# Second-group attention start-up: masking of two score banks moved from Vector to Scalar and GpSimd, with the first FFN slots reordered around it

A Trainium2 kernel in raw Bass, reviewed for correctness before it was run.

## The reference

~~~python
import numpy as np
import jax
import jax.numpy as jnp
def _softmax(x, axis=-1):
    return jax.nn.softmax(x, axis=axis)
def _gelu(x):
    return jax.nn.gelu(x, approximate=True)
def _silu(x):
    return jax.nn.silu(x)
def _sigmoid(x):
    return jax.nn.sigmoid(x)
def _layernorm(x, axis=-1, eps=1e-05):
    m = jnp.mean(x, axis=axis, keepdims=True)
    v = jnp.var(x, axis=axis, keepdims=True)
    return (x - m) / jnp.sqrt(v + eps)
def _scatter_add(tgt, idx, src, axis=0):
    return tgt.at[idx].add(src)
def _segment_sum(src, seg, n):
    return jax.ops.segment_sum(src, seg, n)
kernel_name = 'mk_seq_postln_d1_jaxref_r8_98189b'
def setup_inputs(seed: int=0):
    np.random.seed(seed)
    _w = jnp.asarray
    def _L0_attn_setup():
        import jax, jax.numpy as jnp
        import numpy as np
        B, S, DIM, H = (2, 256, 128, 16)
        D = DIM // H
        def _xavier(key, shape):
            a = float(np.sqrt(6.0 / (shape[0] + shape[1])))
            return jax.random.uniform(key, shape, minval=-a, maxval=a, dtype=jnp.float32)
        def _split_heads(t):
            b, s, _ = t.shape
            return t.reshape(b, s, H, D).transpose(0, 2, 1, 3).reshape(b * H, s, D)
        key = jax.random.key(seed)
        ks = jax.random.split(key, 8)
        x = jax.random.normal(ks[0], (B, S, DIM), dtype=jnp.float32)
        Wq = _xavier(ks[1], (DIM, DIM))
        Wk = _xavier(ks[2], (DIM, DIM))
        Wv = _xavier(ks[3], (DIM, DIM))
        Wo = _xavier(ks[4], (DIM, DIM))
        bq = jax.random.normal(ks[5], (DIM,), dtype=jnp.float32) * 0.02
        bk = jax.random.normal(ks[6], (DIM,), dtype=jnp.float32) * 0.02
        bv = jax.random.normal(ks[7], (DIM,), dtype=jnp.float32) * 0.02
        bo = jnp.zeros((DIM,), dtype=jnp.float32)
        return {'x': x, 'Wq': Wq, 'bq': bq, 'Wk': Wk, 'bk': bk, 'Wv': Wv, 'bv': bv, 'Wo': Wo, 'bo': bo}
    _L0_attn_in = _L0_attn_setup()
    def _L0_ffn_setup():
        import jax, jax.numpy as jnp
        import numpy as np
        N_EXPERTS = 32
        TOP_K = 8
        N_GROUP = 4
        TOPK_GROUP = 2
        ROUTED_SCALING = 2.5
        def _gate(x, gate_w, gate_bias):
            T, E = (x.shape[0], gate_w.shape[0])
            logits = jnp.einsum('th,eh->te', x, gate_w)
            scores = jax.nn.sigmoid(logits)
            scores_choice = scores + gate_bias[None, :]
            grp = scores_choice.reshape(T, N_GROUP, E // N_GROUP)
            top2, _ = jax.lax.top_k(grp, 2)
            group_scores = top2.sum(-1)
            _, grp_idx = jax.lax.top_k(group_scores, TOPK_GROUP)
            group_mask = jax.nn.one_hot(grp_idx, N_GROUP, dtype=scores.dtype).sum(1)
            expert_mask = jnp.repeat(group_mask, E // N_GROUP, axis=1)
            masked = jnp.where(expert_mask > 0, scores_choice, 0.0)
            _, topk_idx = jax.lax.top_k(masked, TOP_K)
            topk_w = jnp.take_along_axis(scores, topk_idx, axis=1)
            topk_w = topk_w / (topk_w.sum(-1, keepdims=True) + 1e-20)
            topk_w = topk_w * ROUTED_SCALING
            return (topk_idx, topk_w)
        def _mlp(x, wg, wu, wd):
            return jnp.einsum('...i,hi->...h', jax.nn.silu(jnp.einsum('...h,ih->...i', x, wg)) * jnp.einsum('...h,ih->...i', x, wu), wd)
        key = jax.random.key(seed)
        ks = jax.random.split(key, 9)
        B, S, H, I = (2, 64, 128, 64)
        w = 0.02
        return {'hidden_states': jax.random.normal(ks[0], (B, S, H), jnp.float32), 'gate_w': jax.random.normal(ks[1], (N_EXPERTS, H), jnp.float32) * w, 'gate_bias': jax.random.normal(ks[2], (N_EXPERTS,), jnp.float32) * w, 'expert_gate': jax.random.normal(ks[3], (N_EXPERTS, I, H), jnp.float32) * w, 'expert_up': jax.random.normal(ks[4], (N_EXPERTS, I, H), jnp.float32) * w, 'expert_down': jax.random.normal(ks[5], (N_EXPERTS, H, I), jnp.float32) * w, 'shared_gate': jax.random.normal(ks[6], (2 * I, H), jnp.float32) * w, 'shared_up': jax.random.normal(ks[7], (2 * I, H), jnp.float32) * w, 'shared_down': jax.random.normal(ks[8], (H, 2 * I), jnp.float32) * w}
    _L0_ffn_in = _L0_ffn_setup()
    _d = {'L0_attn_x': _L0_attn_in['x'], 'L0_attn_Wq': _L0_attn_in['Wq'], 'L0_attn_bq': _L0_attn_in['bq'], 'L0_attn_Wk': _L0_attn_in['Wk'], 'L0_attn_bk': _L0_attn_in['bk'], 'L0_attn_Wv': _L0_attn_in['Wv'], 'L0_attn_bv': _L0_attn_in['bv'], 'L0_attn_Wo': _L0_attn_in['Wo'], 'L0_attn_bo': _L0_attn_in['bo'], 'L0_ffn_gate_w': _L0_ffn_in['gate_w'], 'L0_ffn_gate_bias': _L0_ffn_in['gate_bias'], 'L0_ffn_expert_gate': _L0_ffn_in['expert_gate'], 'L0_ffn_expert_up': _L0_ffn_in['expert_up'], 'L0_ffn_expert_down': _L0_ffn_in['expert_down'], 'L0_ffn_shared_gate': _L0_ffn_in['shared_gate'], 'L0_ffn_shared_up': _L0_ffn_in['shared_up'], 'L0_ffn_shared_down': _L0_ffn_in['shared_down']}
    _x0 = _d['L0_attn_x']
    _d['L0_attn_x'] = jax.random.normal(jax.random.fold_in(jax.random.key(seed), 1), (16, 256, 128), dtype=_x0.dtype)
    del _x0
    return _d
def reference(L0_attn_x, L0_attn_Wq, L0_attn_bq, L0_attn_Wk, L0_attn_bk, L0_attn_Wv, L0_attn_bv, L0_attn_Wo, L0_attn_bo, L0_ffn_gate_w, L0_ffn_gate_bias, L0_ffn_expert_gate, L0_ffn_expert_up, L0_ffn_expert_down, L0_ffn_shared_gate, L0_ffn_shared_up, L0_ffn_shared_down):
    def _L0_attn_ref(x, Wq, bq, Wk, bk, Wv, bv, Wo, bo):
        import jax, jax.numpy as jnp
        import numpy as np
        B, S, DIM, H = (2, 256, 128, 16)
        D = DIM // H
        def _xavier(key, shape):
            a = float(np.sqrt(6.0 / (shape[0] + shape[1])))
            return jax.random.uniform(key, shape, minval=-a, maxval=a, dtype=jnp.float32)
        def _split_heads(t):
            b, s, _ = t.shape
            return t.reshape(b, s, H, D).transpose(0, 2, 1, 3).reshape(b * H, s, D)
        b, s, _ = x.shape
        q = _split_heads(x @ Wq.T + bq)
        k = _split_heads(x @ Wk.T + bk)
        v = _split_heads(x @ Wv.T + bv)
        q = jnp.exp(q)
        k = jnp.exp(k)
        kv = jnp.cumsum(k[:, :, :, None] * v[:, :, None, :], axis=1)
        k1 = jnp.cumsum(k, axis=1)
        num = jnp.einsum('zsD,zsDd->zsd', q, kv)
        den = jnp.sum(q * k1, axis=-1, keepdims=True)
        out = num / den
        out = out.reshape(b, H, s, D).transpose(0, 2, 1, 3).reshape(b, s, DIM)
        return out @ Wo.T + bo
    def _L0_ffn_ref(hidden_states, gate_w, gate_bias, expert_gate, expert_up, expert_down, shared_gate, shared_up, shared_down):
        import jax, jax.numpy as jnp
        import numpy as np
        N_EXPERTS = 32
        TOP_K = 8
        N_GROUP = 4
        TOPK_GROUP = 2
        ROUTED_SCALING = 2.5
        def _gate(x, gate_w, gate_bias):
            T, E = (x.shape[0], gate_w.shape[0])
            logits = jnp.einsum('th,eh->te', x, gate_w)
            scores = jax.nn.sigmoid(logits)
            scores_choice = scores + gate_bias[None, :]
            grp = scores_choice.reshape(T, N_GROUP, E // N_GROUP)
            top2, _ = jax.lax.top_k(grp, 2)
            group_scores = top2.sum(-1)
            _, grp_idx = jax.lax.top_k(group_scores, TOPK_GROUP)
            group_mask = jax.nn.one_hot(grp_idx, N_GROUP, dtype=scores.dtype).sum(1)
            expert_mask = jnp.repeat(group_mask, E // N_GROUP, axis=1)
            masked = jnp.where(expert_mask > 0, scores_choice, 0.0)
            _, topk_idx = jax.lax.top_k(masked, TOP_K)
            topk_w = jnp.take_along_axis(scores, topk_idx, axis=1)
            topk_w = topk_w / (topk_w.sum(-1, keepdims=True) + 1e-20)
            topk_w = topk_w * ROUTED_SCALING
            return (topk_idx, topk_w)
        def _mlp(x, wg, wu, wd):
            return jnp.einsum('...i,hi->...h', jax.nn.silu(jnp.einsum('...h,ih->...i', x, wg)) * jnp.einsum('...h,ih->...i', x, wu), wd)
        orig_shape = hidden_states.shape
        H = orig_shape[-1]
        residuals = hidden_states
        x = hidden_states.reshape(-1, H)
        topk_idx, topk_w = _gate(x, gate_w, gate_bias)
        g = jnp.einsum('th,eih->eti', x, expert_gate)
        u = jnp.einsum('th,eih->eti', x, expert_up)
        outs = jnp.einsum('eti,ehi->eth', jax.nn.silu(g) * u, expert_down)
        outs_t = jnp.transpose(outs, (1, 0, 2))
        gathered = jnp.take_along_axis(outs_t, topk_idx[:, :, None], axis=1)
        final = (gathered * topk_w[:, :, None]).sum(1)
        shared = _mlp(residuals, shared_gate, shared_up, shared_down)
        return final.reshape(orig_shape) + shared
    x = L0_attn_x
    x = _layernorm(x + _L0_attn_ref(x, L0_attn_Wq, L0_attn_bq, L0_attn_Wk, L0_attn_bk, L0_attn_Wv, L0_attn_bv, L0_attn_Wo, L0_attn_bo), axis=-1)
    x = _layernorm(x + _L0_ffn_ref(x, L0_ffn_gate_w, L0_ffn_gate_bias, L0_ffn_expert_gate, L0_ffn_expert_up, L0_ffn_expert_down, L0_ffn_shared_gate, L0_ffn_shared_up, L0_ffn_shared_down), axis=-1)
    return x
_drawn_inputs = setup_inputs
def setup_inputs(seed=0):
    import zlib
    import numpy as np
    out = dict(_drawn_inputs(seed))
    spreads = {'L0_attn_bo': (0.0, 0.1)}
    factors = {'L0_attn_bq': 8.0,
     'L0_attn_bk': 8.0,
     'L0_attn_bv': 2.929,
     'L0_ffn_gate_w': 8.0,
     'L0_ffn_gate_bias': 8.0,
     'L0_ffn_expert_gate': 8.0,
     'L0_ffn_expert_up': 8.0,
     'L0_ffn_expert_down': 8.0,
     'L0_ffn_shared_gate': 8.0,
     'L0_ffn_shared_up': 8.0,
     'L0_ffn_shared_down': 8.0}
    for name, (base, spread) in spreads.items():
        noise = np.random.default_rng([zlib.crc32(name.encode()), seed]).standard_normal(out[name].shape)
        drawn = base * np.exp(spread * noise) if base else spread * noise
        out[name] = jnp.asarray(drawn.astype(out[name].dtype))
    for name, factor in factors.items():
        out[name] = (out[name] * factor).astype(out[name].dtype)
    return out
~~~

## The kernel before

This version passed the check below.

Parts that the change does not touch are left out, as marked.

~~~python
import concourse.bass as bass
from concourse import mybir
from contextlib import ExitStack
TOKENS, DIM = 4096, 128
SEQ, HEADS, HEAD_DIM = 256, 16, 8
EXPERTS, INTER = 32, 64
EXPERT_GROUPS, TOP_K, TOP_GROUPS = 4, 8, 2
ROUTED_SCALING = 2.5
LN_EPS = 1e-5
GROUP = 512
GROUPS = TOKENS // GROUP
TILES = GROUP // 128
SEQS = GROUP // SEQ
CHUNK = 64
CHUNKS = SEQ // CHUNK
QUADS = HEADS // 4
BLOCKS = EXPERTS * INTER // 128 + 1
ROUTED = BLOCKS - 1
PIECES = 4
PIECE = ROUTED // PIECES
SLOTS = BLOCKS
LAG = 4
RING = 4
EARLY_BLOCKS = 9
EARLY_COLS, LATE_COLS = slice(0, 128 * EARLY_BLOCKS), slice(128 * EARLY_BLOCKS, 128 * BLOCKS)
WARM = {"x1": 6, "x1T": 2, "up": 1, "weight": 4, "den": 3, "between": 2}
HALVES = (slice(0, GROUP // 2), slice(GROUP // 2, GROUP))
OUT_SLOTS = (7, 8)
FIRST_BLOCKS = (slice(0, 1), slice(1, 2), slice(2, 4))
POOL_LOWS = (9, 10, 11)
VECTOR_LOWS = BLOCKS - len(POOL_LOWS)
CONST_COLS = {"ident": 128, "block": 128, "tri": 64, "ones": 32, "lower": 16, "head": 4, "spread": 256}
def attention_moe_kernel(nc, xT_d, x_d, attn_w_d, attn_cols_d, bo_d, gate_bias_d,
                         up_d, down_d, const_d, out_d):
    F32, F32R = mybir.dt.float32, mybir.dt.float32r
    ALU = mybir.AluOpType
    ACT = mybir.ActivationFunctionType
    AX = mybir.AxisListType
    ctx = ExitStack()
    with ctx:
        def sb(name, shape, dt=F32):
            return ctx.enter_context(nc.sbuf_tensor(name, shape, dt))
        def sem(name):
            return ctx.enter_context(nc.semaphore(name))
        const = sb("const", [128, sum(CONST_COLS.values())])
        at, views = 0, {}
        for name, n in CONST_COLS.items():
            views[name] = const[:, at:at + n]
            at += n
        ident, block_mask, tri = views["ident"], views["block"], views["tri"]
        head_ones, lower, in_quad, spread = views["ones"], views["lower"], views["head"], views["spread"]
        attn_w = sb("attn_w", [128, 4 * DIM + EXPERTS])
# ... lines 53 to 90 left out
        NE = TILES * EXPERTS
        NG = TILES * EXPERT_GROUPS
# ... lines 93 to 114 left out
        weight_d = nc.dram_tensor("weight_d", (2, EXPERTS, GROUP), F32).ap()
        banks = [ctx.enter_context(nc.psum_tensor(f"bank{i}", [128, 512], F32)) for i in range(8)]
# ... lines 117 to 120 left out
        o_bank = banks[7]
        seq_banks = (o_bank, work_bank)
        def score_bank(m, i):
            return (mid_banks + up_banks + [y_bank] + mid_banks)[i] if m == 0 else ([o_bank, work_bank] + mid_banks)[i % QUADS]
        def spread_banks(m):
            return (work_bank, y_bank) if m == 0 else mid_banks
        resid = mid_banks[0][:, :].rearrange("p (a c) -> p a c", a=TILES)
        route = mid_banks[0]
        exp_neg, score = route[:, 0:NE], route[:, NE:2 * NE]
        ahead = route[:, 2 * NE:3 * NE].rearrange("p (k t h) -> p k t h", t=2, h=EXPERT_GROUPS)
        group_score = route[:, 3 * NE:3 * NE + NG]
        group_rank = route[:, 3 * NE + NG:3 * NE + 2 * NG]
        weight_sum = route[:, 3 * NE + 2 * NG:3 * NE + 2 * NG + TILES]
        apart, const_loaded, zeroed, w_attn_loaded = (sem(n) for n in ("apart", "const_loaded", "zeroed", "w_attn_loaded"))
        gate_loaded, up_loaded, down_loaded, gate_split, up_split, down_split, setup_chain = (
            sem(n) for n in ("gate_loaded", "up_loaded", "down_loaded", "gate_split", "up_split", "down_split", "setup_chain"))
        bias_mm, bias_done, xT_loaded, q_proj = (sem(n) for n in ("bias_mm", "bias_done", "xT_loaded", "q_proj"))
        wqk_split, xT_hi_done, xT_lo_done = (sem(n) for n in ("wqk_split", "xT_hi_done", "xT_lo_done"))
        q_exp, k_proj, k_exp, q_masked, first_masked = (
            sem(n) for n in ("q_exp", "k_proj", "k_exp", "q_masked", "first_masked"))
        v_proj, v_copied, v_spread, kT_turned = (sem(n) for n in ("v_proj", "v_copied", "v_spread", "kT_turned"))
        kT_copied, kv_ready, kv_odd_ready, kv_copied, k_scanned = (
            sem(n) for n in ("kT_copied", "kv_ready", "kv_odd_ready", "kv_copied", "k_scanned"))
        qk_sum_done, scores_ready, probs_done, o_ready = (sem(n) for n in ("qk_sum_done", "scores_ready", "probs_done", "o_ready"))
        den_ready, den_copied, inv_done, inv_turned = (sem(n) for n in ("den_ready", "den_copied", "inv_done", "inv_turned"))
        inv_copied, attn_done, proj_ready, x_tok_loaded = (sem(n) for n in ("inv_copied", "attn_done", "proj_ready", "x_tok_loaded"))
        x_bias_done, resid_done, ln_chain, var1_done = (sem(n) for n in ("x_bias_done", "resid_done", "ln_chain", "var1_done"))
        rstd1_done, x1_done, x1_turned, x1T_copied = (sem(n) for n in ("rstd1_done", "x1_done", "x1_turned", "x1T_copied"))
        x1_hi_done, x1_lo_done, gate_ready, gate_exp, exp_turned = (
            sem(n) for n in ("x1_hi_done", "x1_lo_done", "gate_ready", "gate_exp", "exp_turned"))
        route_chain, weight_done, weight_turned, weightT_copied = (sem(n) for n in ("route_chain", "weight_done", "weight_turned", "weightT_copied"))
        weight_written, g_ready, u_ready, silu_done = (sem(n) for n in ("weight_written", "g_ready", "u_ready", "silu_done"))
        gated_done, hidden_done, down_done, y_copied = (sem(n) for n in ("gated_done", "hidden_done", "down_done", "y_copied"))
        hidden_hi_done, hidden_lo_done, pool_lo_done = (sem(n) for n in ("hidden_hi_done", "hidden_lo_done", "pool_lo_done"))
        y_turned, resid2_done, ln2_chain, var2_done = (sem(n) for n in ("y_turned", "resid2_done", "ln2_chain", "var2_done"))
        rstd2_done, neg_mean2_done, shift2_done = (sem(n) for n in ("rstd2_done", "neg_mean2_done", "shift2_done"))
        out_done, out_stored, last_done = (sem(n) for n in ("out_done", "out_stored", "last_done"))
        last_hidden_done = sem("last_hidden_done")
        wide_loaded = [sem(f"wide_loaded{p}") for p in range(PIECES)]
        first_loaded = [sem(f"first_loaded{i}") for i in range(len(FIRST_BLOCKS))]
        def loads_of(p, groups):
            return 32 * (groups - 1 if p == 0 and groups > 0 else groups)
        def reached(count):
            return max(count, 0)
        def vector_lows(n):
            return n + 1 - sum(i <= n for i in POOL_LOWS)
        def ready_blocks(n, g):
            if g == 0 and n in (1, 2, 3):
                return ((), (0,), (1, 2))[n - 1]
            return (n - 1,) if n >= 1 else ()
        def block_at(n, g):
            return n if g < GROUPS - 1 else (n + 1) % BLOCKS
        def turned_at(m):
            return 9 if m < GROUPS - 1 else 8
        def weights_at(m):
            return 14 if m < GROUPS - 1 else 15
        def place(n, g):
            return (BLOCKS * g + n) % RING
        def schedule(slot):
            def steps(g, *slots, ffn=False, mid=False, front=False, tail=False):
                for n in slots:
                    slot(n, g, g % 2, ffn=ffn, mid=mid, front=front, tail=tail)
            steps(-2, *range(5, SLOTS), front=True)
            steps(-1, *range(7), mid=True)
            steps(-1, 5, 10, front=True)
            steps(-1, *range(7, 14), mid=True)
            steps(-1, 11, 12, 13, front=True)
            steps(0, 0, ffn=True)
            steps(-1, 14, front=True)
            steps(0, 1, ffn=True)
            steps(-1, 14, 16, mid=True)
            steps(0, 2, ffn=True)
            steps(-1, 15, 16, front=True)
            steps(0, 0, 1, 2, mid=True)
            steps(0, *range(3, SLOTS), ffn=True, mid=True, front=True)
            for g in range(1, GROUPS + 1):
                steps(g, *range(SLOTS), ffn=g < GROUPS, mid=g < GROUPS - 1, front=g < GROUPS - 2, tail=True)
        block = ctx.enter_context(nc.Block())
        @block.sync
        def _(sp):
            sp.dma_start(attn_w[:, :], attn_w_d).then_inc(w_attn_loaded, 16)
            sp.dma_start(attn_cols[:, :], attn_cols_d).then_inc(w_attn_loaded, 16)
            def slot(n, g, u, ffn, mid, front, tail):
                m, f = g + 1, g + 2
                if front and f > 0 and n == 5:
                    at = f * GROUP
                    sp.wait_ge(v_proj, reached(SEQS * f))
                    sp.sem_inc(apart, 1)
                    sp.dma_start(xT[:, :], xT_d[:, at:at + GROUP]).then_inc(xT_loaded, 16)
                if front and f > 0 and n == 12:
                    load_rows(f)
                    if f == 1:
                        sp.wait_ge(up_loaded, 16)
                        sp.sem_inc(apart, 1)
                        sp.dma_start(down_raw, down_d).then_inc(down_loaded, 16)
                if g == -2 and n == 5:
# ... lines 217 to 222 left out
                if g == GROUPS and n == 8:
                    for h, (done, count) in enumerate(((last_done, 1), (out_done, 2 * GROUPS - 1))):
                        tiles, at = slice(2 - 2 * h, 4 - 2 * h), (GROUPS - 1) * GROUP + 256 * (1 - h)
                        sp.wait_ge(done, count)
                        sp.sem_inc(apart, 1)
                        sp.dma_start(out_d[at:at + 256, :].rearrange("(a p) c -> p a c", p=128),
                                     out_sb[:, tiles, :]).then_inc(out_stored, 16)
# ... lines 230 to 286 left out
        def _(pe):
            def mm(out, lhsT, rhs, start=True, stop=True, **k):
                return nc.tensor.matmul(out, lhsT, rhs, start=start, stop=stop, **k)
            pe.wait_ge(setup_chain, 2)
            for _ in range(4):
                mm(y_bank[:, 0:256], unread[:, 0:128], unread[:, 128:384])
            pe.wait_ge(w_attn_loaded, 32)
            def up(n, g, u):
                if n == 0:
                    pe.wait_ge(x1_hi_done, reached(g + 1))
# ... lines 297 to 333 left out
            def scores(m, b, quads):
                for c in range(CHUNKS):
                    t = slice(b * SEQ + c * CHUNK, b * SEQ + (c + 1) * CHUNK)
                    for half in range(2):
                        for q in quads:
# ... lines 339 to 341 left out
                            if c == CHUNKS - 1 and half == 1:
                                last.then_inc(scores_ready, 1)
            def between_chunks(m, b):
                if b == 0:
# ... lines 346 to 348 left out
                    if m > 0:
                        pe.wait_ge(probs_done, SEQS * QUADS * m + QUADS + 1)
                for c in range(CHUNKS - 1):
                    t = slice(b * SEQ + (c + 1) * CHUNK, (b + 1) * SEQ)
                    mm(o_bank[:, t], kv_blocks[:, b, c, :], qT[:, t], start=c == 0, stop=False,
                       skip_group_check=True)
            def within_chunks(m, b):
                pe.wait_ge(probs_done, reached(SEQS * QUADS * m + QUADS * (b + 1)))
                pe.wait_ge(v_spread, reached(SEQS * m + b + 1))
                for c in range(CHUNKS):
# ... lines 359 to 364 left out
                if b == SEQS - 1:
                    last.then_inc(o_ready, 1)
            def projection(f, bank, w, cols):
                if f < 2:
# ... lines 369 to 375 left out
            def slot(n, g, u, ffn, mid, front, tail):
# ... lines 377 to 385 left out
                if mid and n == turned_at(m) + 1:
# ... lines 387 to 390 left out
                    for i in range(TILES):
                        last = mm(mid_banks[0][EXPERTS * i:EXPERTS * (i + 1), 0:128],
                                  gate_wT, x1T[:, 128 * i:128 * i + 128])
                    last.then_inc(gate_ready, 1)
                if ffn and n >= LAG:
                    down(n - LAG, g)
                if mid and not front and n == 10:
                    turn_exponentials(m)
                if tail and n == 4:
# ... lines 400 to 402 left out
                    if mid:
                        pe.wait_ge(probs_done, SEQS * QUADS * m + QUADS + 2)
                    for i in range(TILES):
                        if t == GROUPS - 1 and i == TILES // 2:
# ... lines 407 to 411 left out
                            last.then_inc(y_turned, 1)
                if mid and n == 0:
                    pe.wait_ge(qk_sum_done, reached(m + 1))
                    if m == 1:
                        keep_warm(WARM["den"])
                    if m == 0:
                        pe.wait_ge(kv_copied, SEQS)
                    else:
                        pe.wait_ge(probs_done, reached(SEQS * QUADS * m + 2))
                    for i in range(TILES):
                        last = mm(work_bank[2 * HEADS * i:2 * HEADS * (i + 1), 0:128],
                                  head_ones, k_sum[:, 128 * i:128 * i + 128])
                    last.then_inc(den_ready, 1)
                if mid and n == 1:
                    if m == 0:
                        pe.wait_ge(probs_done, 2)
                        scores(m, 1, (2, 3))
                    else:
                        pe.wait_ge(probs_done, SEQS * QUADS * m + QUADS)
                        pe.wait_ge(den_copied, m + 1)
                        scores(m, 1, range(QUADS))
                if mid and n == 2:
                    if m == 1:
                        keep_warm(WARM["between"])
                    between_chunks(m, 0)
                    within_chunks(m, 0)
                if mid and n == 3:
                    between_chunks(m, 1)
                if mid and n == (3 if m == 0 else 4):
                    pe.wait_ge(inv_done, reached(m + 1))
                    pe.wait_ge(probs_done, reached(SEQS * QUADS * m + (6 if m == 0 else SEQS * QUADS)))
                    for i in range(2):
                        for half in range(2):
                            rows = slice(64 * half, 64 * half + 64)
                            last = mm(spread_banks(m)[half][:, 128 * i:128 * i + 128],
                                      spread[rows, 128 * i:128 * i + 128], inv_den[rows, :])
                            if i == 1:
# ... lines 449 to 456 left out
                if mid and n == turned_at(m):
                    if m == 0:
                        keep_warm(WARM["x1"])
                    pe.wait_ge(x1_done, reached(m + 1))
                    pe.wait_ge(inv_copied, reached(m + 1))
                    for i in range(TILES):
                        last = nc.tensor.transpose(mid_banks[1][:, 128 * i:128 * i + 128],
                                                   x1[1 - u][:, i, :], ident)
                    last.then_inc(x1_turned, 1)
                if front and n == 10:
# ... lines 467 to 537 left out
        def _(act):
# ... lines 539 to 559 left out
            def slot(n, g, u, ffn, mid, front, tail):
                m, f = g + 1, g + 2
                if tail and n == 4:
# ... lines 563 to 565 left out
                    for c in (HALVES if t == GROUPS - 1 else (slice(0, GROUP),)):
                        nc.scalar.activation(yT[:, c], y_bank[:, c], ACT.Copy).then_inc(y_copied, 1)
                if ffn:
                    act.wait_ge(g_ready, reached(BLOCKS * g + n + 1))
# ... lines 570 to 583 left out
                if mid and n == turned_at(m):
                    act.wait_ge(x1_turned, reached(m + 1))
                    act.wait_ge(gate_ready, reached(m))
                    act.wait_ge(x1_lo_done, reached(m))
                    nc.scalar.activation(x1T[:, :], mid_banks[1][:, :], ACT.Copy).then_inc(x1T_copied, 1)
                    act.wait_ge(u_ready, reached(BLOCKS * (m - 1) + 1))
                    nc.scalar.activation(x1_hi[1 - u][:, :], mid_banks[1][:, :], ACT.Copy
                                         ).then_inc(x1_hi_done, 1)
                if mid and n == turned_at(m) + 1:
# ... lines 593 to 596 left out
                if front and n == 10:
                    act.wait_ge(k_proj, reached(f + 1))
                    act.wait_ge(o_ready, reached(f))
                    act.wait_ge(kT_turned, reached(SEQS * f))
                    act.wait_ge(k_scanned, reached(SEQS * f))
# ... lines 602 to 606 left out
                if front and n in (11, 12):
                    b = n - 11
                    act.wait_ge(v_proj, reached(SEQS * f + b + 1))
                    if b == 0:
                        act.wait_ge(kv_ready, reached(f))
                        act.wait_ge(kv_odd_ready, reached(f))
                    nc.scalar.activation(v_tok[:, 2 * b:2 * b + 2, :].rearrange("p i c -> p (i c)"),
                                         seq_banks[b][:, 0:SEQ], ACT.Copy).then_inc(v_copied, 1)
                if front and f > 1 and n in (12, 13):
                    masked_queries(f, 2 * (n - 12), 2 * (n - 12) + 1)
                if front and n == 13:
                    for b in range(SEQS):
                        act.wait_ge(kT_turned, reached(SEQS * f + b + 1))
                        nc.scalar.activation(k_tok[:, 2 * b:2 * b + 2, :].rearrange("p i c -> p (i c)"),
                                             seq_banks[b][:, SEQ:2 * SEQ], ACT.Copy).then_inc(kT_copied, 1)
                if front and f == 0 and n == 13:
                    masked_queries(f, 2, 3)
                if front and f == 1 and n == 13:
                    masked_queries(f, 0, 1, 2, 3)
                if front and n >= 15:
                    b = n - 15
                    if b == 0:
                        act.wait_ge(zeroed, 1)
                        act.wait_ge(o_ready, reached(f))
                    act.wait_ge(v_copied, reached(SEQS * f + b + 1))
                    for half in range(2):
                        for odd in range(2):
                            rows, dims = slice(64 * half, 64 * half + 64), slice(HEAD_DIM * half, HEAD_DIM * (half + 1))
                            first = (b * CHUNKS + 2 * odd) * QUADS
                            last = nc.scalar.activation(
                                v_pair[rows, first:first + 2 * QUADS, 0:4:3, dims],
                                v_tok[64 * odd:64 * odd + 64, 2 * b:2 * b + 2, :].rearrange(
                                    "p i (q j d) -> p (i q) j d", j=2, d=16)[:, :, :, dims], ACT.Copy)
                    last.then_inc(v_spread, 1)
                if mid and n == weights_at(m):
                    act.wait_ge(weight_turned, reached(m + 1))
                    act.wait_ge(weight_written, reached(16 * m))
                    nc.scalar.activation(weightT[:, :], mid_banks[1][0:EXPERTS, :], ACT.Copy
                                         ).then_inc(weightT_copied, 1)
                if tail and n == 0:
                    high_part(BLOCKS - 1, g - 1)
                if mid and n == 0:
                    act.wait_ge(den_ready, reached(m + 1))
                    act.wait_ge(inv_done, reached(m))
                    nc.scalar.activation(den_cols[:, :], work_bank[:, 0:128], ACT.Copy).then_inc(den_copied, 1)
                if ffn:
                    for b in ready_blocks(n, g):
                        high_part(b, g)
# ... lines 655 to 662 left out
                if g == -2 and n == 16:
                    act.wait_ge(gate_loaded, 16)
                    nc.scalar.activation(gate_hi[:, :], gate_raw, ACT.Copy).then_inc(gate_split, 1)
                if g == -1 and mid and n == 0:
                    act.wait_ge(up_loaded, 16)
                    nc.scalar.activation(up_hi[:, :], up_raw, ACT.Copy).then_inc(up_split, 1)
                if g == -1 and mid and n == 5:
                    act.wait_ge(down_loaded, 16)
                    nc.scalar.activation(down_hi[:, :], down_raw, ACT.Copy).then_inc(down_split, 1)
                if g == 0 and n == 6:
                    nc.scalar.activation(wqk_hi[:, :], attn_w[:, 0:2 * DIM], ACT.Copy).then_inc(wqk_split, 1)
                if front and f > 1 and n == 7:
                    act.wait_ge(xT_loaded, 16 * (f + 1))
                    act.wait_ge(q_proj, f)
                    nc.scalar.activation(xT_hi[:, :], xT[:, :], ACT.Copy).then_inc(xT_hi_done, 1)
            schedule(slot)
        @block.vector
        def _(dve):
            V = nc.vector
            V.memset(neg_half[:, :], -0.5).then_inc(setup_chain, 1)
            V.memset(unread[:, :], 0.0).then_inc(setup_chain, 1)
            dve.wait_ge(w_attn_loaded, 32)
            V.tensor_copy(bv_wide[:, :], attn_cols[:, 2:3].to_broadcast([128, 128])).then_inc(setup_chain, 1)
            dve.sem_inc(resid2_done, 1)
            def rows_bias():
# ... lines 688 to 695 left out
            def masked_probs(m, pair):
                for i in (2 * pair, 2 * pair + 1):
                    b, q = divmod(i, QUADS)
                    dve.wait_ge(scores_ready, reached(SEQS * QUADS * m + i + 1))
                    if i == 0:
                        dve.wait_ge(o_ready, reached(m))
                    V.tensor_tensor(probs[:, b, q, :, :, :].rearrange("p c j s -> p (c j) s"),
                                    score_bank(m, i)[:, :].rearrange("p (c s) -> p c s", s=CHUNK),
                                    tri.unsqueeze(1).to_broadcast([128, 2 * CHUNKS, CHUNK]), ALU.mult
                                    ).then_inc(probs_done, 1)
            NORM_LINKS = 2
            def norm_stats(rows, st, mv, var, chain, base, done):
# ... lines 708 to 722 left out
            ROUTE_LINKS = 15
# ... lines 724 to 778 left out
            def masked_states(f):
                dve.wait_ge(o_ready, reached(f))
                dve.wait_ge(kv_odd_ready, reached(f + 1))
                V.tensor_tensor(kv_blocks[:, :, 1, :],
# ... lines 783 to 790 left out
            def k_totals(f):
                dve.wait_ge(k_exp, reached(f + 1))
                dve.wait_ge(den_ready, reached(f))
                for b in range(SEQS):
                    k = kT[:, b * SEQ:(b + 1) * SEQ]
                    V.tensor_tensor_scan(k_sum[:, b * SEQ:(b + 1) * SEQ], k, k if f < 2 else route[:, 0:SEQ], 0.0, ALU.add, ALU.bypass
                                         ).then_inc(k_scanned, 1)
            def low_parts(n, g, ffn, tail):
                if tail and n == 0:
                    low_part(BLOCKS - 1, g - 1)
# ... lines 801 to 804 left out
            def last_rows(t, u):
# ... lines 806 to 808 left out
                for h, c in enumerate(HALVES):
                    tiles = slice(2 * h, 2 * h + 2)
                    dve.wait_ge(y_turned, t + 1 + h)
                    V.tensor_tensor(out_sb[:, tiles, :].rearrange("p a c -> p (a c)"), (work_bank, o_bank)[h][:, c],
                                    x1[u][:, tiles, :].rearrange("p a c -> p (a c)"), ALU.add
                                    ).then_inc(resid2_done, 1)
                    dve.wait_ge(resid2_done, t + 2 + h)
# ... lines 816 to 818 left out
                dve.wait_ge(ln2_chain, NORM_LINKS * t + 2)
                dve.sem_inc(apart, 1)
                for i in range(TILES):
                    last = V.bn_aggr(mean_var2[:, i, :], stats2[:, i, :])
                last.then_inc(ln2_chain, 1)
                dve.wait_ge(ln2_chain, NORM_LINKS * t + 3)
                V.tensor_scalar(var2[:, :], mean_var2[:, :, 1], LN_EPS, None, ALU.add).then_inc(var2_done, 1)
                V.tensor_scalar(neg_mean2[:, :], mean_var2[:, :, 0], -1.0, None, ALU.mult).then_inc(neg_mean2_done, 1)
                dve.wait_ge(rstd2_done, t + 1)
                for i in (2, 3):
                    last = V.tensor_scalar(out_sb[:, i, :], out_sb[:, i, :], mean_var2[:, i, 0:1], rstd2[:, i:i + 1],
                                           ALU.subtract, ALU.mult)
                last.then_inc(last_done, 1)
            def slot(n, g, u, ffn, mid, front, tail):
                m, f = g + 1, g + 2
                if ffn and g == 0 and n == 0:
                    masked_states(1)
                if ffn:
                    dve.wait_ge(u_ready, reached(BLOCKS * g + n + 1))
                    dve.wait_ge(silu_done, reached(BLOCKS * g + n + 1))
                    V.tensor_tensor(units[place(n, g)][:, :], up_banks[(2 * n + 1) % 3][:, :], units[place(n, g)][:, :], ALU.mult
                                    ).then_inc(gated_done, 1)
                if g == GROUPS - 1 and block_at(n, g) == ROUTED:
                    dve.wait_ge(wide_loaded[PIECES - 1], loads_of(PIECES - 1, GROUPS))
                    dve.wait_ge(gated_done, BLOCKS * g + n + 1)
                    V.tensor_tensor(units[place(n, g)][:, :], units[place(n, g)][:, :],
                                    weight_wide[:, 2 * PIECE - 1, :], ALU.mult).then_inc(last_hidden_done, 1)
                if mid and n < 3:
                    masked_probs(m, 1 + n)
                if mid and n == (0 if m == 0 else 2):
                    dve.wait_ge(den_copied, reached(m + 1))
                    dve.wait_ge(inv_turned, reached(2 * m))
                    V.reciprocal(inv_den[:, :], den_cols[:, :]).then_inc(inv_done, 1)
                if tail and n == 4 and g < GROUPS:
                    t = g - 1
                    dve.wait_ge(y_turned, reached(t + 1))
                    dve.wait_ge(out_stored, reached(16 * t))
                    V.tensor_tensor(out_sb[:, :, :].rearrange("p a c -> p (a c)"), work_bank[:, :],
                                    x1[1 - u][:, :, :].rearrange("p a c -> p (a c)"), ALU.add
                                    ).then_inc(resid2_done, 1)
                    dve.wait_ge(resid2_done, reached(t + 2))
                    dve.wait_ge(rstd2_done, reached(t))
                    dve.wait_ge(shift2_done, reached(t))
                    norm_stats(out_sb, stats2, mean_var2, var2, ln2_chain, NORM_LINKS * t, var2_done)
                    V.tensor_scalar(neg_mean2[:, :], mean_var2[:, :, 0], -1.0, None, ALU.mult).then_inc(neg_mean2_done, 1)
                if g == GROUPS and n == 4:
                    last_rows(g - 1, 1 - u)
                if mid and n == 5:
                    dve.wait_ge(o_ready, reached(m + 1))
                    dve.wait_ge(inv_copied, reached(m + 1))
                    dve.wait_ge(proj_ready, reached(m))
                    V.tensor_tensor(attnT[:, :], o_bank[:, :], inv_denT[:, :], ALU.mult).then_inc(attn_done, 1)
                if mid and n == 6:
                    dve.wait_ge(proj_ready, reached(m + 1))
# ... lines 873 to 879 left out
                if mid and n == 7:
                    dve.wait_ge(rstd1_done, reached(m + 1))
                    dve.wait_ge(resid2_done, reached(m))
                    normalise(x1[1 - u], resid, mean_var, rstd1, x1_done)
                    if m == 0:
                        k_totals(1)
# ... lines 886 to 912 left out
        def _(pool):
            G = nc.gpsimd
            G.memset(v_pair[:, :, :, :], 0.0).then_inc(zeroed, 1)
            def rows_and_bias(m):
                pool.wait_ge(x_tok_loaded, reached(16 * (m + 1)))
                pool.wait_ge(resid_done, reached(m))
                pool.wait_ge(bias_done, 1)
                G.tensor_tensor(x_bias[:, :, :], x_tok[:, :, :],
                                row_bias[:, :].unsqueeze(1).to_broadcast([128, TILES, DIM]), ALU.add
                                ).then_inc(x_bias_done, 1)
            def weight_lows(low, raw, high, split, cols):
                pool.wait_ge(split, 1)
                G.tensor_tensor(low[:, cols], raw[:, cols], high[:, cols].bitcast(F32), ALU.subtract
                                ).then_inc(split, 1)
            def q_times_totals(f):
                pool.wait_ge(k_scanned, reached(SEQS * (f + 1)))
                pool.wait_ge(q_exp, reached(f + 1))
                G.tensor_tensor(k_sum[:, :], k_sum[:, :], qT[:, :], ALU.mult).then_inc(qk_sum_done, 1)
            def slot(n, g, u, ffn, mid, front, tail):
                m, f = g + 1, g + 2
                if ffn and block_at(n, g) > 0 and (g < GROUPS - 1 or block_at(n, g) < ROUTED):
                    w = block_at(n, g) - 1
                    if g == 0 and w in (0, 1, 2):
                        pool.wait_ge(first_loaded[w], 32)
                    elif w % PIECE == 0:
                        pool.wait_ge(wide_loaded[w // PIECE], loads_of(w // PIECE, g + 1))
                    pool.wait_ge(gated_done, reached(BLOCKS * g + n + 1))
                    G.tensor_tensor(units[place(n, g)][:, :], units[place(n, g)][:, :],
                                    weight_wide[:, w % (2 * PIECE), :], ALU.mult
                                    ).then_inc(hidden_done, 1)
                if mid and m > 0 and n == 3:
                    rows_and_bias(m)
                if tail and n == 4:
                    t = g - 1
                    pool.wait_ge(var2_done, reached(t + 1))
                    pool.wait_ge(out_done, reached(2 * t))
                    G.tensor_tensor(rstd2[:, :], var2[:, :], neg_half[:, :], ALU.pow).then_inc(rstd2_done, 1)
                if tail and n == 5:
                    t = g - 1
                    pool.wait_ge(rstd2_done, reached(t + 1))
                    pool.wait_ge(neg_mean2_done, reached(t + 1))
                    G.tensor_tensor(shift2[:, :], neg_mean2[:, :], rstd2[:, :], ALU.mult).then_inc(shift2_done, 1)
                if mid and n == 6:
                    pool.wait_ge(setup_chain, 2)
                    pool.wait_ge(var1_done, reached(m + 1))
                    pool.wait_ge(x1_done, reached(m))
                    G.tensor_tensor(rstd1[:, :], var1[:, :], neg_half[:, :], ALU.pow).then_inc(rstd1_done, 1)
                if g == 0 and n == 7:
                    pool.wait_ge(wqk_split, 1)
                    G.tensor_tensor(wqk_lo[:, :], attn_w[:, 0:2 * DIM], wqk_hi[:, :].bitcast(F32), ALU.subtract
                                    ).then_inc(wqk_split, 1)
                if front and f > 1 and n == 8:
                    pool.wait_ge(xT_hi_done, f - 1)
                    G.tensor_tensor(xT_lo[:, :], xT[:, :], xT_hi[:, :].bitcast(F32), ALU.subtract).then_inc(xT_lo_done, 1)
                if mid and n == turned_at(m):
                    pool.wait_ge(x1T_copied, reached(m + 1))
                    pool.wait_ge(x1_hi_done, reached(m + 1))
                    pool.wait_ge(u_ready, reached(BLOCKS * (m - 1) + 1))
                    G.tensor_tensor(x1_lo[1 - u][:, :], x1T[:, :], x1_hi[1 - u][:, :].bitcast(F32), ALU.subtract
                                    ).then_inc(x1_lo_done, 1)
                if front and f != 1 and n == 15:
                    q_times_totals(f)
                if mid and m == 0 and n == 13:
                    q_times_totals(1)
                if ffn and n - 1 in POOL_LOWS:
                    pool.wait_ge(hidden_hi_done, reached(BLOCKS * g + n))
                    b = place(n - 1, g)
                    G.tensor_tensor(hidden_lo[b][:, :], units[b][:, :], hidden_hi[b][:, :].bitcast(F32), ALU.subtract
                                    ).then_inc(pool_lo_done, 1)
                if g == -2 and n == 16:
                    rows_and_bias(0)
                    weight_lows(gate_lo, gate_raw, gate_hi, gate_split, EARLY_COLS)
                    weight_lows(up_lo, up_raw, up_hi, up_split, EARLY_COLS)
                    weight_lows(gate_lo, gate_raw, gate_hi, gate_split, LATE_COLS)
                if g == -1 and mid and n == 9:
                    weight_lows(up_lo, up_raw, up_hi, up_split, LATE_COLS)
                if g == -1 and mid and n == 10:
                    pool.wait_ge(down_split, 1)
                    G.tensor_tensor(down_lo[:, :], down_raw, down_hi[:, :].bitcast(F32), ALU.subtract
                                    ).then_inc(down_split, 1)
            schedule(slot)
def _constants():
# ... lines 995 to 997 left out
    parts = {
        "ident": p == np.arange(128)[None, :],
        "block": head == np.arange(128)[None, :] // HEAD_DIM,
        "tri": p % CHUNK <= np.arange(CHUNK)[None, :],
        "ones": head == np.arange(2 * HEADS)[None, :] % HEADS,
        "lower": (np.arange(16)[None, :] % 4 < np.arange(16)[None, :] // 4) & (p >= 0),
        "head": head % 4 == np.arange(4)[None, :],
        "spread": p % 64 == 32 * (np.arange(256)[None, :] // 128) + np.arange(256)[None, :] % 128 // HEAD_DIM,
    }
    return np.concatenate([parts[n] for n in CONST_COLS], axis=1).astype(np.float32)
def kernel(**inputs):
    import numpy as np
# ... lines 1010 to 1034 left out
    args = [nc.dram_tensor(k, v.shape, F32, kind="ExternalInput").ap() for k, v in arrays.items()]
    out = nc.dram_tensor("out_dram", (TOKENS, DIM), F32, kind="ExternalOutput").ap()
# ... lines 1037 to 1040 left out
~~~

## The change

While the pipeline fills, the Vector engine is the bottleneck between the second group's scores and its attention output. For that group only, the Scalar engine copies score quads 2 and 3 of the first sequence out of PSUM and GpSimd applies the causal mask in place. Vector then only publishes the two results on `probs_done`. FFN slot 3 of group 0 is issued before the second group's middle slots, its high/low splits are deferred to slot 4, and the warm-up matmuls before the denominators are dropped.

~~~diff
--- before.py
+++ after.py
@@ -22,9 +22,9 @@
 LAG = 4
 RING = 4
 EARLY_BLOCKS = 9
 EARLY_COLS, LATE_COLS = slice(0, 128 * EARLY_BLOCKS), slice(128 * EARLY_BLOCKS, 128 * BLOCKS)
-WARM = {"x1": 6, "x1T": 2, "up": 1, "weight": 4, "den": 3, "between": 2}
+WARM = {"x1": 6, "x1T": 2, "up": 1, "weight": 4, "den": 0, "between": 2}
 HALVES = (slice(0, GROUP // 2), slice(GROUP // 2, GROUP))
 OUT_SLOTS = (7, 8)
 FIRST_BLOCKS = (slice(0, 1), slice(1, 2), slice(2, 4))
 POOL_LOWS = (9, 10, 11)
@@ -135,8 +135,9 @@
         gate_loaded, up_loaded, down_loaded, gate_split, up_split, down_split, setup_chain = (
             sem(n) for n in ("gate_loaded", "up_loaded", "down_loaded", "gate_split", "up_split", "down_split", "setup_chain"))
         bias_mm, bias_done, xT_loaded, q_proj = (sem(n) for n in ("bias_mm", "bias_done", "xT_loaded", "q_proj"))
         wqk_split, xT_hi_done, xT_lo_done = (sem(n) for n in ("wqk_split", "xT_hi_done", "xT_lo_done"))
+        probs_copied, probs_masked = (sem(n) for n in ("probs_copied", "probs_masked"))
         q_exp, k_proj, k_exp, q_masked, first_masked = (
             sem(n) for n in ("q_exp", "k_proj", "k_exp", "q_masked", "first_masked"))
         v_proj, v_copied, v_spread, kT_turned = (sem(n) for n in ("v_proj", "v_copied", "v_spread", "kT_turned"))
         kT_copied, kv_ready, kv_odd_ready, kv_copied, k_scanned = (
@@ -164,10 +165,10 @@
             return max(count, 0)
         def vector_lows(n):
             return n + 1 - sum(i <= n for i in POOL_LOWS)
         def ready_blocks(n, g):
-            if g == 0 and n in (1, 2, 3):
-                return ((), (0,), (1, 2))[n - 1]
+            if g == 0 and n in (1, 2, 3, 4):
+                return ((), (0,), (), (1, 2, 3))[n - 1]
             return (n - 1,) if n >= 1 else ()
         def block_at(n, g):
             return n if g < GROUPS - 1 else (n + 1) % BLOCKS
         def turned_at(m):
@@ -190,10 +191,12 @@
             steps(0, 1, ffn=True)
             steps(-1, 14, 16, mid=True)
             steps(0, 2, ffn=True)
             steps(-1, 15, 16, front=True)
-            steps(0, 0, 1, 2, mid=True)
-            steps(0, *range(3, SLOTS), ffn=True, mid=True, front=True)
+            steps(0, 3, ffn=True)
+            steps(0, 0, 1, 2, 3, mid=True)
+            steps(0, 3, front=True)
+            steps(0, *range(4, SLOTS), ffn=True, mid=True, front=True)
             for g in range(1, GROUPS + 1):
                 steps(g, *range(SLOTS), ffn=g < GROUPS, mid=g < GROUPS - 1, front=g < GROUPS - 2, tail=True)
         block = ctx.enter_context(nc.Block())
         @block.sync
@@ -426,9 +429,11 @@
                     if m == 0:
                         pe.wait_ge(probs_done, 2)
                         scores(m, 1, (2, 3))
                     else:
-                        pe.wait_ge(probs_done, SEQS * QUADS * m + QUADS)
+                        pe.wait_ge(probs_done, SEQS * QUADS * m + (QUADS if m > 1 else 2))
+                        if m == 1:
+                            pe.wait_ge(probs_copied, 2)
                         pe.wait_ge(den_copied, m + 1)
                         scores(m, 1, range(QUADS))
                 if mid and n == 2:
                     if m == 1:
@@ -622,8 +627,14 @@
                 if front and f == 0 and n == 13:
                     masked_queries(f, 2, 3)
                 if front and f == 1 and n == 13:
                     masked_queries(f, 0, 1, 2, 3)
+                if front and f == 1 and n == 16:
+                    act.wait_ge(o_ready, 1)
+                    for q in (2, 3):
+                        act.wait_ge(scores_ready, SEQS * QUADS + q + 1)
+                        nc.scalar.activation(probs[:, 0, q, :, :, :].rearrange("p c j s -> p (c j s)"),
+                                             score_bank(1, q)[:, :], ACT.Copy).then_inc(probs_copied, 1)
                 if front and n >= 15:
                     b = n - 15
                     if b == 0:
                         act.wait_ge(zeroed, 1)
@@ -842,9 +853,12 @@
                     dve.wait_ge(wide_loaded[PIECES - 1], loads_of(PIECES - 1, GROUPS))
                     dve.wait_ge(gated_done, BLOCKS * g + n + 1)
                     V.tensor_tensor(units[place(n, g)][:, :], units[place(n, g)][:, :],
                                     weight_wide[:, 2 * PIECE - 1, :], ALU.mult).then_inc(last_hidden_done, 1)
-                if mid and n < 3:
+                if mid and n < 3 and not (m == 1 and n == 0):
+                    if m == 1 and n == 1:
+                        dve.wait_ge(probs_masked, 2)
+                        dve.sem_inc(probs_done, 2)
                     masked_probs(m, 1 + n)
                 if mid and n == (0 if m == 0 else 2):
                     dve.wait_ge(den_copied, reached(m + 1))
                     dve.wait_ge(inv_turned, reached(2 * m))
@@ -969,8 +983,14 @@
                     pool.wait_ge(x1_hi_done, reached(m + 1))
                     pool.wait_ge(u_ready, reached(BLOCKS * (m - 1) + 1))
                     G.tensor_tensor(x1_lo[1 - u][:, :], x1T[:, :], x1_hi[1 - u][:, :].bitcast(F32), ALU.subtract
                                     ).then_inc(x1_lo_done, 1)
+                if front and f == 1 and n == 16:
+                    for q in (2, 3):
+                        pool.wait_ge(probs_copied, q - 1)
+                        own = probs[:, 0, q, :, :, :].rearrange("p c j s -> p (c j) s")
+                        G.tensor_tensor(own, own, tri.unsqueeze(1).to_broadcast([128, 2 * CHUNKS, CHUNK]), ALU.mult
+                                        ).then_inc(probs_masked, 1)
                 if front and f != 1 and n == 15:
                     q_times_totals(f)
                 if mid and m == 0 and n == 13:
                     q_times_totals(1)
~~~

## The check

The check is the build for the chip, then a run in the instruction-level simulator with its race detector on. The run must end, and the outputs must be finite and agree with the reference within bounds. The ways it can end:

A. it passes
B. a data race: two accesses to the same memory (SBUF, PSUM or DRAM) that nothing orders, a PSUM bank conflict among them
C. a semaphore race: a wait that different increments can meet, or an increment or clear that is not ordered with a wait and can change what the wait sees
D. deadlock or hang: instructions wait on each other for ever, whether the build finds the cycle, the simulator stops, or the run times out
E. NaN or inf turns up in an output or on the way
F. wrong values: finite, but they differ from the reference by more than the check allows
G. a read of memory that was never written or still holds another tile's data, or an access out of bounds
H. the build refuses the kernel: no space, an operand or instruction that the hardware rules do not allow, or a check of the builder such as low-precision accumulation
I. the chip stops the program with an error

## The review, before the run

**`probs[:, 0, 2..3]` at m=1.**
- The last readers are the m=0 `within_chunks` matmuls. ACT waits `o_ready` 1 before overwriting.
- Pool waits `probs_copied` 1 and then 2 (`q - 1`) before masking in place.
- DVE waits `probs_masked` 2 and then runs `dve.sem_inc(probs_done, 2)`. PE waits for 8+4=12 in `within_chunks(1, 0)`.
- At m=2 DVE rewrites the region after `o_ready` 2. The chain is closed.

**PSUM banks.**
- For m=1, quads 0 to 3 sit in `o_bank`, `work_bank`, `mid_banks[0]` and `mid_banks[1]`.
- ACT waits `scores_ready` 11 and 12, so each bank's matmuls are finished. DVE reads the other two banks meanwhile, so no bank is shared.
- PE rewrites all four at mid slot 1. `probs_done` 10 releases `o_bank` and `work_bank`, `probs_copied` 2 releases the mid banks, and `den_copied` 2 releases the denominators in `work_bank`.
- `between_chunks(1, 0)` needs `probs_done` 13, which is quad 4. This is unchanged.

**Counts on `probs_done`.** m=0 leaves 8. Quads 0 and 1 give 10, the `sem_inc` gives 12, and quads 4 to 7 give 16. The total per group is still 8, so later waits keep their meaning.

**Least trusted place.**
- `dve.sem_inc(probs_done, 2)` follows two engine increments on the same semaphore, and PE's wait for 10 is meant for those two.
- The Trainium skill's PSUM page says a sequencer-only instruction waits for dispatch, not completion, of earlier engine work.
- `probs_masked` 2 does not by itself imply that DVE finished quads 0 and 1. Between them and the increment only FFN slot 3's product is issued.
- In time the order is comfortable: the increment follows two ACT copies and two Pool passes of 512 columns each. By program order all increments come from one engine.
- A detector that models the sequencer apart from the datapath could object. One that orders an engine's increments by program order will not.
- Letting Pool increment `probs_done` directly would have been worse. The existing `dve.sem_inc(resid2_done, 1)` shows the form is accepted, though there it precedes every engine increment.

**Deadlock.**
- ACT and Pool do the new work in front slot 16 of f=1, before FFN slot 3. It needs only PE's first-sequence scores. PE's mid slot 0 already required `probs_done` 10, so those scores are issued earlier; the exact line is hidden.
- `up(3)` needs banks 0 and 1, freed by block 1's gated product and block 2's silu, both issued earlier.
- DVE stops on `probs_masked` at mid slot 1, and Pool's mask depends on nothing DVE does later. No cycle was found.

**FFN ring.**
- Block 0 is split at slot 2 and blocks 1, 2 and 3 at slot 4. Every block is still split exactly once.
- Slot 4 reuses place 0, whose block is already split. Slot 5 reuses place 1, split during slot 4.
- `down(0)` runs at slot 4 and `down(1)` at slot 5, so LAG=4 still holds.

**Schedule.** Group 0 slot 3 is now visited three times with disjoint flags. No visible statement keyed only on `g == 0 and n == 3` would repeat. Front slot 3 of f=2 is kept.

**Other points.**
- Pool reads `tri` without its own wait for the constant load. Earlier DVE masks used `tri`, and the order passes through PE, `scores_ready` and `probs_copied`.
- The ACT view `(c j s)` is 8×64=512 columns, matching the bank. Pool's broadcast form is already used in `rows_and_bias`, and in-place Pool products already occur on `k_sum`.
- GpSimd touches only SBUF here.
- Copy followed by a 0/1 multiply gives the same values as the old product, assuming `probs` is plain F32; its declaration is hidden.
- `keep_warm(0)` should issue nothing; its body is hidden too.
- Two more semaphores stay below the 256 on the core, of which some are reserved.

Chances: A 63%, B 8%, C 15%, D 6%, E 1%, F 2%, G 1%, H 3%, I 1%.

Forecast: A.

## The result

The version failed with a semaphore race.

~~~text
SemaphoreRace: DVE (I-5457) increments semaphore 136:probs_done from 10 to 12 and is not ordered after PE (I-765)'s wait for it >= 10, which can be met by DVE (I-5450) (incremented it to 9), DVE (I-5452) (incremented it to 10) and also by this update: on hardware the wait may pass after either.
~~~

## The repair

A later version passed the same check. Against the failing version:

~~~diff
--- before.py
+++ after.py
@@ -851,18 +851,19 @@
                                     ).then_inc(gated_done, 1)
                 if g == GROUPS - 1 and block_at(n, g) == ROUTED:
                     dve.wait_ge(wide_loaded[PIECES - 1], loads_of(PIECES - 1, GROUPS))
                     dve.wait_ge(gated_done, BLOCKS * g + n + 1)
                     V.tensor_tensor(units[place(n, g)][:, :], units[place(n, g)][:, :],
                                     weight_wide[:, 2 * PIECE - 1, :], ALU.mult).then_inc(last_hidden_done, 1)
                 if mid and n < 3 and not (m == 1 and n == 0):
                     if m == 1 and n == 1:
                         dve.wait_ge(probs_masked, 2)
+                        dve.wait_ge(scores_ready, SEQS * QUADS + QUADS + 1)
                         dve.sem_inc(probs_done, 2)
                     masked_probs(m, 1 + n)
                 if mid and n == (0 if m == 0 else 2):
                     dve.wait_ge(den_copied, reached(m + 1))
                     dve.wait_ge(inv_turned, reached(2 * m))
                     V.reciprocal(inv_den[:, :], den_cols[:, :]).then_inc(inv_done, 1)
                 if tail and n == 4 and g < GROUPS:
                     t = g - 1
                     dve.wait_ge(y_turned, reached(t + 1))
~~~

## Why

**The fault.** At m=1 the change lets Vector publish GpSimd's two masked quads with a bare semaphore instruction:

`dve.wait_ge(probs_masked, 2)`
`dve.sem_inc(probs_done, 2)`

SEQS is 2 and QUADS is 4, so m=0 leaves `probs_done` at 8. Vector's masks of quads 0 and 1 take it to 9 and 10 through `.then_inc(probs_done, 1)` on the engine instruction. The new update takes it from 10 to 12, as the message prints.

Two printed PE waits ask for 10 at m=1. Mid slot 0 has `reached(SEQS * QUADS * m + 2)`, in front of the denominator matmuls into `work_bank`. Mid slot 1 has `SEQS * QUADS * m + (QUADS if m > 1 else 2)`, in front of `scores(m, 1, range(QUADS))`. Both are meant to be met by the two Vector masks.

Nothing makes the +2 come after either wait. Vector reaches it through `probs_masked` 2. That comes from Pool, Pool follows `probs_copied`, and ACT copies after `scores_ready` 11 and 12. Those first-sequence scores do not depend on PE having passed either wait. The product of FFN slot 3 precedes the update on Vector, but on PE that slot precedes mid slot 0.

So 8+2 is also 10, and the update alone could satisfy a wait meant for two finished masks. The message says this: the wait "can be met by" the increments to 9 and 10 "and also by this update".

**Why the update and not any later increment.** The checker's exact rule is not shown, but the code gives a comparison. In `between_chunks(m, 0)` PE waits for `SEQS * QUADS * m + QUADS + 1`. Vector's mask of i=5 makes the next increment after waiting only for a `scores_ready` count that PE raised one slot earlier. That increment is not ordered after the PE wait either, yet the versions before and after the failing one both passed with it. It rides on an engine instruction, as does the increment to 13 just before it. The inference is that engine increments from one engine count as ordered among themselves, while `sem_inc` does not count as ordered behind engine work that no wait or explicit drain before it shows complete. The Trainium skill's "PSUM — Partial Sum Buffer" page gives a reason for such a rule: a sequencer-only instruction waits for earlier work to be dispatched, not completed.

**The repair.** One line does it: `dve.wait_ge(scores_ready, SEQS * QUADS + QUADS + 1)`, a wait for 13. The thirteenth increment comes from the first quad of `scores(1, 1, ...)`, which PE issues after both waits for 10. When Vector sees 13, PE has passed them, so the +2 can no longer meet either.

This is a cure. It also means that the value 10 really came from the two masks, so 12 stands for four finished quads.

It adds no cycle. `scores(1, 1, ...)` needs `probs_done` 10, `probs_copied` 2 and `den_copied` 2, none of which needs the +2. Vector's next instruction, the mask of i=4, waits for `scores_ready` 13 anyway, so the stall only moves ahead of the update.

The repair leaves the other edits alone: `WARM["den"]`, `ready_blocks`, the reordered steps, the ACT copies and the Pool masks. The passing run clears them for this check.

**Not settled.** The message does not say which PE line is I-765. It may be either printed wait or one in lines left out. The repair covers both printed ones.

## On a chip

In principle yes: by the skill's PSUM page a sequencer increment can fire while earlier engine work is in flight, so PE could pass its wait for 10 and write `work_bank` or `o_bank` while Vector still reads scores there, which that page describes as a bank collision with wrong data. In practice the window looks narrow, since by the code the update follows two ACT copies and two Pool products; no chip run is shown.

## The review in hindsight

The review named this very line as its least trusted place, gave C 15%, and forecast A. It saw that "`probs_masked` 2 does not by itself imply that DVE finished quads 0 and 1", and it cited the dispatch rule that makes this matter.

It then set the finding aside with "In time the order is comfortable" and "One that orders an engine's increments by program order will not." The first is a timing estimate, not an ordering. The second supposes that a sequencer increment ranks with engine increments, against the rule the review had just cited.

The precedent `dve.sem_inc(resid2_done, 1)` could not support it, because the review itself noted that it comes before every engine increment on that semaphore.

Two checks were open in the code. The arithmetic is 8+2=10, exactly the count PE waits for at mid slots 0 and 1. And tracing back from `probs_masked` through Pool, ACT and `scores_ready` 11 and 12 meets no event that follows those PE waits. The deadlock and ring checks stand, as the repaired version left that code unchanged and passed. The bank check leaned on `probs_done` 10 meaning two finished masks, which the repair secures.

## What to carry to other kernels

When a bare semaphore increment joins a semaphore that engine instructions also raise, add its amount to each value that the semaphore can have before the last of those instructions finishes and look for a wait that the sum can meet. Program order on one engine does not close that gap, because a sequencer instruction waits only for dispatch of earlier work. For each wait meant for those instructions that the sum can meet, check that the increment comes after a wait or an explicit drain that shows those instructions complete, or after something the waiting engine produces after that wait, as the `scores_ready` 13 wait arranges here, and that nothing on that path needs the increment. A timing margin is not such an ordering.
